# A change to a kernel

A Trainium2 kernel in Tile. Each change is traced through the code before it is run; then its result is given, and at the end why.

## The inputs

From the reference program:

~~~python
kernel_name = 'mk_gnn_preln_d1_gnn_r8_da88e5'
~~~

The reference program's inputs, by name, type and shape:

~~~text
x: float32 [12500, 128]
src: int32 [412500]
dst: int32 [412500]
edge_attr_64: float32 [412500, 64]
L0_gnn_Wn: float32 [128, 128]
L0_gnn_bn: float32 [128]
L0_gnn_Wq: float32 [128, 128]
L0_gnn_bq: float32 [128]
L0_gnn_Wk: float32 [128, 128]
L0_gnn_bk: float32 [128]
L0_gnn_Wv: float32 [128, 128]
L0_gnn_bv: float32 [128]
L0_gnn_We: float32 [64, 128]
L0_gnn_be: float32 [128]
L0_gnn_A1: float32 [384, 128]
L0_gnn_b1: float32 [128]
L0_gnn_A2: float32 [128, 8]
L0_gnn_b2: float32 [8]
L0_gnn_gamma: float32 [128]
L0_gnn_beta: float32 [128]
~~~

## The kernel

This version passes the check below. Parts that the changes do not touch are left out, as marked.

~~~python
from contextlib import ExitStack
from itertools import chain
import concourse.bass as bass
import concourse.tile as tile
from concourse import mybir
from concourse.bass import ds, ts
from concourse.masks import make_identity
from concourse._compat import with_exitstack
FP = mybir.dt.float32
BF = mybir.dt.bfloat16
F16 = mybir.dt.float16
I32 = mybir.dt.int32
U8 = mybir.dt.uint8
F8 = mybir.dt.float8e4
AF = mybir.ActivationFunctionType
ALU = mybir.AluOpType
AX = mybir.AxisListType
ET = mybir.EngineType
PSUM = bass.MemoryType.PSUM
DRAM = bass.MemoryType.DRAM
P = 128
D = 128
DE = 64
H = 8
EPS = 1e-5
SLOPE = 0.2
SUPER = 8
WIN = 42
QUAD = 4
UNIT = (2, 3, 4)
RING = 72
RROWS = 20
UNIT_TILES = 12
LANES = 8
QBLOCKS = 12
TABS = 3
OUT = 128
STR = 5
DIG = 10
PIECE = 100
ROW = 2 * D + 1
MARK = 2048.0
MAGIC = float(3 << 22)
NGRP = 4
AHEAD_GRP = 6
NB = 4
FIRST = 1
BEHIND = 3
AHEAD = 140
LEAD = 4
SURE = 3.75
CHUNKS = ((57, 4), (43, 4), (43, 4), (43, 3), (33, 3), (33, 3), (33, 3), (33, 3), (33, 3), (33, 3), (19, 2))
BECAUSE = "worked out within these bounds on the chip"
def _ceil(a, b):
    return -(-a // b)
def interleave(*jobs):
    jobs = [[g, max(n, 1), 0] for g, n in jobs]
    while jobs:
        job = min(jobs, key=lambda j: (j[2] + 0.5) / j[1])
        try:
            next(job[0])
            job[2] += 1
        except StopIteration:
            jobs.remove(job)
def some_steps(job, n):
    for _ in range(n):
        next(job, None)
        yield
class Later:
    def __init__(self):
        self.now = 0
        self.todo = {}
    def after(self, steps, job):
        self.todo.setdefault(self.now + steps, []).append(job)
    def step(self):
        self.now += 1
        for job in self.todo.pop(self.now, []):
            job()
    def rest(self):
        while self.todo:
            self.step()
            yield
@with_exitstack
def kernel_body(ctx: ExitStack, tc: tile.TileContext, n_edges, x, src, dst, ea, w_nv, w_qt, w_kt,
                    w_et, a1, a2, rows, cols, b2, out):
    nc = tc.nc
    NP = x.shape[0]
    NTN = NP // P
    NT = src.shape[1]
    NG = NT // SUPER
    NBIN = DIG * DIG
    assert NTN <= NBIN <= OUT and 2 * 5 * DIG <= NBIN and NG <= 512 and NP >= WIN
    chunks = []
    g0 = 0
    whole = sum(n for n, _ in CHUNKS)
    for i, (n, _) in enumerate(CHUNKS):
        n = NG - g0 if i == len(CHUNKS) - 1 else max(1, round(NG * n / whole))
        chunks.append((g0, n))
        g0 += n
    NC = len(chunks)
    means = [(min((g0 + n) * SUPER * P, n_edges) - g0 * SUPER * P) / NTN for g0, n in chunks]
    tiles_of = []
    for c in reversed(range(NC)):
        mean = sum(means[c:])
        needed = mean + SURE * mean ** 0.5 - P * sum(tiles_of)
        tiles_of.insert(0, max(_ceil(int(needed) + 1, P), CHUNKS[c][1]))
    chunks = [(g0, n, t, NTN * t) for (g0, n), t in zip(chunks, tiles_of)]
    unit_of = [max(u for u in UNIT if u == UNIT[0] or u * t <= UNIT_TILES) for t in tiles_of]
    units_in = [_ceil(NTN, u) for u in unit_of]
    sizes = [max(t for _, _, _, t in chunks[c::TABS]) * P for c in range(TABS)]
    assert all(chunks[c][3] * P == sizes[c] for c in range(TABS)) and all(u in UNIT for u in unit_of)
    base_of = [sum(sizes[:c % TABS]) for c in range(NC)]
    most_cols = max(n for _, n, _, _ in chunks) * SUPER
    spare = sum(sizes)
    assert all((n * SUPER) % (8 * STR) in (0, *range(LANES, 8 * STR)) for _, n, _, _ in chunks)
    from_slot = []
    carried = 0
    for c in range(TABS):
        mean = means[c] + carried
        carried = max(0, mean - tiles_of[c] * P)
        from_slot.append(min(tiles_of[c] * P, 8 * int((mean - SURE * mean ** 0.5) / 8)))
        assert 0 <= tiles_of[c] * P - from_slot[c] <= 2 * P
    room = [from_slot[c] if c < TABS else tiles_of[c] * P for c in range(NC)]
    most_tiles = max(u * t for u, t in zip(unit_of, tiles_of))
    NU = max(units_in)
    def quads_of(ct, nb):
        apart = [(s * ct + a, s * ct + min(a + QUAD, ct)) for s in range(nb) for a in range(0, ct, QUAD)]
        whole = [(a, min(a + QUAD, nb * ct)) for a in range(0, nb * ct, QUAD)]
        return apart if len(apart) == len(whole) else whole
    units = []
    start = 0
    for c, (_, _, ct, _) in enumerate(chunks):
        un = unit_of[c]
        nq = len(quads_of(ct, un))
# ... lines 135 to 144 left out
    const = ctx.enter_context(tc.tile_pool(name="const", bufs=1))
    keep = ctx.enter_context(tc.tile_pool(name="keep", bufs=1))
    dram = ctx.enter_context(tc.tile_pool(name="dram", bufs=1, space=DRAM))
    hn_tab = dram.tile([NP, D], FP, name="hn_tab")
    q_tab = dram.tile([NP, 3 * D], BF, name="q_tab")
    kv_tab = dram.tile([NP, 6 * D], BF, name="kv_tab")
    off_d = dram.tile([NT, P], U8, name="off_d")
    pl_d = dram.tile([4 * most_tiles, P], U8, name="pl_d")
    qrow_d = dram.tile([P, NT], I32, name="qrow_d")
    flag_d = dram.tile([P, NT], FP, name="flag_d")
    tab = dram.tile([spare + 8 * STR * P, ROW], FP, name="tab")
    late = ctx.enter_context(tc.tile_pool(name="late", bufs=1))
# ... lines 157 to 160 left out
    def wait_for(ins, other, reason):
        tc.add_manual_dep(ins, other.name, mybir.DependencyInfo(mybir.DependencyClass.Sync, mybir.DependencyReason.DATA),
                          reason=reason)
    def clear_ends(c):
        size = chunks[c][2] * P
        k = size - from_slot[c]
        for b in range(NTN if k > 0 else 0):
            at = base_of[c] + (b + 1) * size
            i = nc.sync.dma_start(out=tab[at - k:at, :].rearrange("(p j) r -> p (j r)", j=2), in_=blank[0:k // 2, :])
            for other in chain(*sent[:c]):
                tc.declare_no_dep(i.ins, other, reason="edges of the chunks before take no slot that is zeroed")
            ends_of[c].append(i.ins)
            yield
    ident = const.tile([P, P], FP, name="ident")
    make_identity(nc, ident)
    ident_b = const.tile([P, P], BF, name="ident_b")
    nc.vector.tensor_copy(ident_b, ident)
    ones = const.tile([P, P], FP, name="ones")
    nc.vector.memset(ones, 1.0)
    scratch = ExitStack()
    once = scratch.enter_context(tc.tile_pool(name="once", bufs=1))
    first = once.tile([P, P], FP, name="first")
# ... lines 183 to 186 left out
    first_b = const.tile([P, P], F16, name="first_b")
    nc.vector.tensor_copy(first_b, first)
    rest_b = const.tile([P, P], F16, name="rest_b")
    nc.vector.tensor_sub(rest_b, ones, first)
    def iota(name, n, base, step, mult, kind=FP, p=P, pattern=None):
        i = once.tile([p, n], I32, name=name + "_i")
        nc.gpsimd.iota(i, pattern=pattern or [[step, n]], base=base, channel_multiplier=mult)
        f = const.tile([p, n], kind, name=name)
        nc.vector.tensor_copy(f, i)
        return f
    slot_of = [iota(f"slot_of{c}", ct, 0, 1, ct) for c, (_, _, ct, _) in enumerate(chunks)]
    filled = [late.tile([P, NTN], FP, name=f"filled{c}") for c in range(4)]
    carry = [late.tile([P, NTN], FP, name=f"carry{c}") for c in range(2)]
    hole = late.tile([P, 8], FP, name="hole")
    hole_i = late.tile([P, 8], I32, name="hole_i")
    zeros = late.tile([P, ROW], FP, name="zeros")
    nc.vector.memset(zeros, 0.0)
    shift_of = [late.tile([P, 1], FP, name=f"shift_of{c}") for c in range(2)]
    iota_f = iota("iota_f", P, 1, 1, 0)
    bins_f = iota("bins_f", NBIN, 0, 1, 0)
    bins_b = const.tile([P, NBIN, STR], BF, name="bins_b")
# ... lines 208 to 212 left out
    rows_in = const.tile([STR * DIG, DIG], FP, name="rows_in")
# ... lines 214 to 216 left out
    same = const.tile([STR * DIG, STR], FP, name="same")
    first_row = once.tile([STR * DIG, 1], FP, name="first_row")
# ... lines 219 to 221 left out
    third = const.tile([P, 1], FP, name="third")
# ... lines 223 to 227 left out
    a2_sb = const.tile([P, 32], FP, name="a2_sb")
    nc.vector.memset(a2_sb, 0.0)
    nc.scalar.dma_start(out=a2_sb[:, :H], in_=a2)
    b2_all = const.tile([P, H + 1], FP, name="b2_all")
    bend, line = (1.0 - SLOPE) / 2.0, (1.0 + SLOPE) / (1.0 - SLOPE)
# ... lines 233 to 235 left out
    w_ea = const.tile([P, 2, D], FP, name="w_ea")
    pools = [ctx.enter_context(tc.tile_pool(name="count", bufs=2)), ctx.enter_context(tc.tile_pool(name="plan", bufs=1)),
             ctx.enter_context(tc.tile_pool(name="ps_c", bufs=1, space=PSUM))]
    beside = []
    def pools_of(c):
        return beside if c == 1 else pools
    ps_t = ctx.enter_context(tc.tile_pool(name="ps_t", bufs=1, space=PSUM))
    t_bank = ps_t.tile([P, 512], FP, name="t_bank")
    with tc.tile_pool(name="bias_row", bufs=1) as bp:
        b2_row = bp.tile([1, 32], FP, name="b2_row")
# ... lines 246 to 252 left out
    beta3 = const.tile([3, D], BF, name="beta3")
# ... lines 254 to 256 left out
    place1 = keep.tile([P, NT], U8, name="place1")
    block = keep.tile([P, NT], U8, name="block")
    base_i = keep.tile([1, NG], I32, name="base_i")
    trips = keep.tile([1, NC + 1], I32, name="trips")
    left = keep.tile([P, 1], FP, name="left")
    nc.vector.memset(left, 0.0)
    t_end = n_edges // P
    live = keep.tile([P, NT - t_end + 1], FP, name="live")
    slots = {}
    bounds = {}
    def index(c):
        g0, n, _, _ = chunks[c]
        t0, m = g0 * SUPER, n * SUPER
        raw_src, raw_dst = (xp.tile([P, most_cols], I32, name=name)[:, :m] for name in ("raw_src", "raw_dst"))
        nc.sync.dma_start(out=raw_src, in_=src[:, t0:t0 + m])
        nc.sync.dma_start(out=raw_dst, in_=dst[:, t0:t0 + m])
        yield
        whole, f, offset = (xp.tile([P, most_cols + STR], FP, name=name)[:, :m] for name in ("whole", "f", "offset"))
        nc.vector.tensor_scalar(whole, raw_src, 0.5, 1.0 / NTN, op0=ALU.add, op1=ALU.mult)
        nc.vector.tensor_scalar(whole, whole, -0.5, MAGIC, op0=ALU.add, op1=ALU.add)
        yield
        nc.vector.tensor_scalar(place1[:, t0:t0 + m], whole, -MAGIC, 1.0, op0=ALU.add, op1=ALU.add)
        nc.vector.tensor_scalar(whole, whole, -MAGIC, None, op0=ALU.add)
        yield
        nc.vector.scalar_tensor_tensor(f, whole, -float(NTN), raw_src, op0=ALU.mult, op1=ALU.add)
        yield
        head = xp.tile([1, NG], FP, name="head")
        nc.vector.tensor_tensor(head[:, :n], raw_dst[0:1, :].rearrange("p (g k) -> p g k", k=SUPER)[:, :, 0],
                                bounds["all"][:, g0:g0 + n], op=ALU.min)
        nc.vector.tensor_copy(base_i[:, g0:g0 + n], head[:, :n])
        nc.tensor.matmul(t_bank[:, :n], lhsT=ones[0:1, :], rhs=head[:, :n], start=True, stop=True)
        yield
        nc.vector.tensor_sub(offset.rearrange("p (g k) -> p g k", k=SUPER), raw_dst.rearrange("p (g k) -> p g k", k=SUPER),
                             t_bank[:, :n].unsqueeze(2).to_broadcast([P, n, SUPER]))
        yield
        nc.vector.scalar_tensor_tensor(raw_src, f, float(P), whole, op0=ALU.mult, op1=ALU.add)
        inside = xp.tile([P, most_cols + STR], FP, name="whole")[:, :m]
        nc.vector.tensor_scalar(inside, offset, 0.0, None, op0=ALU.is_ge)
        yield
        nc.scalar.dma_start(out=qrow_d[:, t0:t0 + m], in_=raw_src)
        nc.vector.scalar_tensor_tensor(inside, offset, float(WIN), inside, op0=ALU.is_lt, op1=ALU.mult)
        yield
        if t0 + m > t_end:
            at = max(t_end, t0)
            nc.vector.tensor_mul(inside[:, at - t0:], inside[:, at - t0:], live[:, at - t_end:t0 + m - t_end])
        nc.vector.tensor_scalar(inside, inside, -float(OUT), float(OUT), op0=ALU.mult, op1=ALU.add)
        nc.vector.tensor_add(block[:, t0:t0 + m], f, inside)
        yield
        nc.vector.tensor_scalar(offset, offset, -1.0, float(WIN), op0=ALU.max, op1=ALU.min)
        nc.vector.tensor_scalar(offset, offset, 1.0, None, op0=ALU.add)
        yield
        for k, at in enumerate(range(0, m, QUAD * P)):
            w = min(QUAD * P, m - at)
            for j in range(_ceil(w, P)):
                r = min(P, w - j * P)
                nc.tensor.transpose(t_bank[:r, ts(j, P)], offset[:, at + j * P:at + j * P + r], ident)
            yield
            off_t = xp.tile([P, QUAD, P], U8, name=f"off_t{k % 2}")
            j = w // P
            if j > 0:
                nc.scalar.activation(off_t[:, 0:j, :], t_bank[:, 0:j * P].rearrange("p (j e) -> p j e", j=j), AF.Copy)
                nc.scalar.dma_start(out=off_d[t0 + at:t0 + at + j * P, :].rearrange("(j p) e -> p j e", p=P), in_=off_t[:, 0:j, :])
            if w > j * P:
                r = w - j * P
                nc.scalar.activation(off_t[:r, j, :], t_bank[:r, ts(j, P)], AF.Copy)
                nc.scalar.dma_start(out=off_d[t0 + at + j * P:t0 + at + w, :], in_=off_t[:r, j, :])
            yield
    def index_steps(c):
        return 12 + 2 * _ceil(chunks[c][1] * SUPER, QUAD * P)
    def whole_run():
        if t_end < NT:
            e_i = xp.tile([P, NT - t_end], I32, name="e_i")
            nc.gpsimd.iota(e_i, pattern=[[P, NT - t_end]], base=t_end * P, channel_multiplier=1)
            nc.vector.tensor_scalar(live[:, :NT - t_end], e_i, float(n_edges), None, op0=ALU.is_lt)
        bound_i = xp.tile([1, NG], I32, name="bound_i")
        nc.gpsimd.iota(bound_i, pattern=[[AHEAD, NG]], base=FIRST * NB * P - BEHIND * AHEAD - WIN, channel_multiplier=0)
        bounds["all"] = xp.tile([1, NG], FP, name="bound")
        nc.vector.tensor_scalar(bounds["all"], bound_i, float(NP - WIN), None, op0=ALU.min)
# ... lines 335 to 337 left out
    def count(c):
        g0, n, _, _ = chunks[c]
        cp, ip, ps_c = pools_of(c)
        hist = ps_c.tile([P, 512], FP, name="run")
# ... lines 342 to 346 left out
        for p0 in range(first_tile, last_tile, piece):
            w = min(piece, last_tile - p0)
            deep = ip.tile([P, piece if c == 0 else NBIN * STR // 2], FP, name="f" if c == 0 else "deep")
# ... lines 350 to 352 left out
            hi = cp.tile([P, piece], BF, name="hi")
# ... lines 354 to 356 left out
            lo = ip.tile([P, piece], BF, name="lo")
# ... lines 358 to 361 left out
            for t0 in range(0, w, wide):
                groups = _ceil(min(wide, w - t0), STR)
                if c == 0:
                    both = [xp.tile([P, wide * DIG], F16, name=f"one{i}_{t0 // wide % 2}") for i in range(2)]
                else:
                    one = cp.tile([P, NBIN, STR], F16, name="one").rearrange("p a b -> p (a b)")
# ... lines 368 to 382 left out
        below[c] = so = pools_of(c)[1].tile([STR * DIG, STR + 1, DIG], FP, name="below")
# ... lines 384 to 389 left out
    def plan(c):
        ct = chunks[c][2]
        _, ip, ps_c = pools_of(c)
        bank = ps_c.tile([P, 512], FP, name="run")
        tens = ip.tile([P, NBIN * STR // 2], FP, name="deep")[:STR * DIG, 0:NBIN]
# ... lines 395 to 399 left out
        least = ip.tile([P, 2], FP, name="least")
# ... lines 401 to 418 left out
        some = values(trips[0:1, c:c + 1], ET.Pool, 1)[0]
# ... lines 420 to 432 left out
    def values(row, engine, high):
        return nc.values_load_multi_w_load_instructions(
            row, engines=[engine], min_val=0, max_val=high, skip_runtime_bounds_check_because=BECAUSE)[1]
    def place_slots(c):
        g0, n, ct, tiles = chunks[c]
# ... lines 438 to 440 left out
        slots[c] = [late.tile([P, batch], I32, name=f"slots{c % 2}_{k}") for k in range(_ceil(nt, batch))]
        flags = {}
        first_none = max(0, t_end - g0 * SUPER)
        run = ps_c.tile([P, 512], FP, name="run")
        strips = run[:, :STR * NBIN].rearrange("p (b s) -> p b s", s=STR)
        half = DIG // 2
        for a in range(0, DIG, half):
            tens = ip.tile([P, NBIN * STR // 2], FP, name="deep")[:STR * DIG, :]
# ... lines 449 to 460 left out
        def select(t0):
            m = min(STR, nt - t0)
            if t0 % batch == 0:
                w = min(batch, nt - t0)
                near[:] = [cp.tile([P, batch], BF, name="near")]
                nc.vector.tensor_copy(near[0][:, :w], block[:, g0 * SUPER + t0:g0 * SUPER + t0 + w])
            one = cp.tile([P, NBIN, STR], F16, name="one")
            nc.vector.tensor_tensor(
                one[:, :, :m], bins_b[:, :, :m],
                near[0][:, t0 % batch:t0 % batch + m].unsqueeze(1).to_broadcast([P, NBIN, m]), op=ALU.is_equal)
            ones_of[t0] = one[:, :, :m]
        def add(t0, matrix):
            o = ones_of[t0]
            nc.tensor.matmul(strips[:, :, :o.shape[2]], lhsT=matrix, rhs=o, start=False, stop=False, skip_group_check=True)
        to_put = []
        def put_flags():
            for t0, t1, rank in to_put:
                nc.sync.dma_start(out=flag_d[:, g0 * SUPER + t0:g0 * SUPER + t1], in_=rank[:, :t1 - t0])
            to_put.clear()
        def settle(t0, t1):
# ... lines 481 to 485 left out
            rank = cp.tile([P, 8 * STR], FP, name="rank")
# ... lines 487 to 489 left out
            to = cp.tile([P, 8 * STR], FP, name="to")
            if c < NC - 1:
                nxt = chunks[c + 1][2] * P
                far = cp.tile([P, 8 * STR], FP, name="far")
# ... lines 494 to 506 left out
            some = cp.tile([P, 1], FP, name="some")
# ... lines 508 to 511 left out
        for t0 in range(0, nt, STR):
# ... lines 513 to 518 left out
            if t0 == done:
                flags[t0] = cp.tile([P, batch], FP, name="num")
            if t0 + STR < nt:
                select(t0 + STR)
            num = flags[done][:, t0 - done:t0 - done + m]
            nc.vector.tensor_reduce(num, strips[:, :NTN, :m].rearrange("p b m -> p m b"), AX.X, ALU.max)
            if t0 + m - done == batch or t0 + m == nt:
                settle(done, t0 + m)
            yield
        put_flags()
    def ready(c):
        yield from count(c)
        yield from plan(c)
        yield from place_slots(c)
    def ready_steps(c):
        nt = chunks[c][1] * SUPER
        return _ceil(nt, (8 if c == 0 else 5) * STR) + 4 + 2 * _ceil(nt, STR)
    def ready_planned():
        return _ceil(chunks[0][1] * SUPER, 8 * STR) + 3
    def ready_enough():
        return ready_steps(0) - 2 * _ceil(chunks[0][1] * SUPER, STR) + 2 * 8 + 1
    def nodes():
        xts, hns, partss, rests, tpos, hTs, means, sqs, rs, mp = {}, {}, {}, {}, {}, {}, {}, {}, {}, {}
        size = {b: min(NB, NTN - b * NB) for b in range(_ceil(NTN, NB))}
        def load(b):
            n = size[b]
            xts[b] = np_.tile([P, NB, D], FP, name="xt")
            nc.sync.dma_start(out=xts[b][:, :n, :], in_=x_c[:, b * NB:b * NB + n, :])
        def centre(b):
            n, y = size[b], xts[b][:, :size[b], :]
            mean = np_.tile([P, NB], FP, name="mean_n")
            nc.vector.tensor_reduce(mean[:, :n], y, AX.X, ALU.add)
            nc.vector.tensor_scalar(mean[:, :n], mean[:, :n], 1.0 / D, None, op0=ALU.mult)
            nc.vector.tensor_sub(y, y, mean[:, :n].unsqueeze(2).to_broadcast([P, n, D]))
        def square(b):
            n = size[b]
            sqs[b] = np_.tile([P, NB, D], FP, name="sq_n")
            nc.scalar.activation(sqs[b][:, :n, :], xts[b][:, :n, :], AF.Square)
        def spread(b):
            n = size[b]
            var = np_.tile([P, NB], FP, name="var_n")
            nc.vector.tensor_reduce(var[:, :n], sqs.pop(b)[:, :n, :], AX.X, ALU.add)
            rs[b] = np_.tile([P, NB], FP, name="rstd_n")
            nc.vector.tensor_scalar(rs[b][:, :n], var[:, :n], 1.0 / D, EPS, op0=ALU.mult, op1=ALU.add)
        def root(b):
            nc.scalar.activation(rs[b][:, :size[b]], rs[b][:, :size[b]], AF.Sqrt)
        def scale(b):
            n, y = size[b], xts[b][:, :size[b], :]
            r = rs.pop(b)
            nc.vector.reciprocal(r[:, :n], r[:, :n])
            nc.vector.tensor_mul(y, y, r[:, :n].unsqueeze(2).to_broadcast([P, n, D]))
        def turn(b):
            tpos[b] = tps.tile([P, NB, P], FP, name="tp")
            xt = xts.pop(b)
            for j in range(size[b]):
                nc.tensor.transpose(tpos[b][:, j, :], xt[:, j, :], ident)
        def relu(b):
            n = size[b]
            hTs[b] = np_.tile([P, NB, P], FP, name="hT")
            nc.scalar.activation(hTs[b][:, :n, :], tpos.pop(b)[:, :n, :], AF.Relu)
            hns[b] = np_.tile([P, NB, D], FP, name="hn")
            partss[b] = np_.tile([P, NB, 3, 3 * D], BF, name="parts")
        def project(b, j):
            mp[b, j] = mps.tile([P, 4, D], FP, name="mp")
            flat = mp[b, j].rearrange("p a d -> p (a d)")
            nc.tensor.matmul(flat, lhsT=hTs[b][:, j, :], rhs=w_all.rearrange("p a d -> p (a d)"), start=True, stop=False,
                             skip_group_check=True)
            nc.tensor.matmul(flat, lhsT=once3, rhs=bias3, start=False, stop=True, skip_group_check=True)
        def keep_h(b, j):
            nc.vector.tensor_copy(hns[b][:, j, :], mp[b, j][:, 0, :])
        def upper(b, j):
            nc.scalar.activation(partss[b][:, j, 0, :], mp[b, j][:, 1:4, :].rearrange("p a d -> p (a d)"), AF.Copy)
        def lower(b, j):
            rests[b, j] = rest = np_.tile([P, 3 * D], FP, name="rest")
            nc.vector.tensor_sub(rest, mp.pop((b, j))[:, 1:4, :].rearrange("p a d -> p (a d)"), partss[b][:, j, 0, :])
        def middle(b, j):
            nc.scalar.activation(partss[b][:, j, 1, :], rests[b, j], AF.Copy)
        def lowest(b, j):
            nc.vector.tensor_sub(partss[b][:, j, 2, :], rests.pop((b, j)), partss[b][:, j, 1, :])
        def store(b):
            t0, n = b * NB, size[b]
            parts = partss.pop(b)[:, :n]
            for s in range(3):
                i = nc.sync.dma_start(out=kv_c[:, t0:t0 + n, ts(s, 2 * D)], in_=parts[:, :, s, D:])
                for other in win_loads:
                    tc.declare_no_dep(i.ins, other, reason="windows before lie in nodes that were done by then")
            nc.scalar.dma_start(out=hn_c[:, t0:t0 + n, :], in_=hns.pop(b)[:, :n, :])
            for s in range(3):
                nc.scalar.dma_start(out=q_c[:, t0:t0 + n, ts(s, D)], in_=parts[:, :, s, 0:D])
            stored[0] += n
        when = {}
        def at(t, order, job, *args):
            when.setdefault(t, []).append((order, len(when.get(t, ())), job, args))
        for b in size:
            t = 28 * b
            at(t - 52, 9, load, b)
            for k, job in enumerate((centre, square, spread, root, scale)):
                at(t - 16 + 2 * k, 8, job, b)
            at(t - 5, 0, turn, b)
            at(t - 3, 0, relu, b)
            for j in range(size[b]):
# ... lines 620 to 622 left out
                at(u + 4, 5, keep_h, b, j)
                at(u + 5, 5, lower, b, j)
                at(u + 7, 4, middle, b, j)
                at(u + 9, 5, lowest, b, j)
            at(t + 35, 7, store, b)
        for t in range(min(when), max(when) + 1):
            for _, _, job, args in sorted(when.get(t, []), key=lambda j: j[:2]):
                job(*args)
            yield
    stored = [0]
    node_at = [0, 28 * _ceil(NTN, NB) + 35 - 2 * LEAD]
    acc = ctx.enter_context(tc.tile_pool(name="acc", bufs=1)).tile([P, NTN, D], FP, name="acc")
    most = late.tile([P, 1], FP, name="most")
    sums = late.tile([P, 1], FP, name="sums")
    less_of = [late.tile([P, NU], FP, name=f"less_of{c}") for c in range(2)]
    nothing = late.tile([P, 1], FP, name="nothing")
    nc.vector.memset(nothing, 1e30)
    sums_of = [late.tile([P, NU], FP, name=f"sums_of{c}") for c in range(2)]
    def sum_chunk(c, most_in):
        last = units_in[c] - 1
        less = less_of[c % 2][:, 0:last + 1]
        most_in = most_in[:, 0:last + 1]
        nc.scalar.activation(most_in, less, AF.Exp, bias=less[:, last:last + 1], scale=-1.0)
        if c > 0:
            fade = late.tile([P, 1], FP, name="fade_sums")
            old = units_in[c - 1] - 1
            nc.scalar.activation(fade, less_of[1 - c % 2][:, old:old + 1], AF.Exp, bias=less[:, last:last + 1], scale=-1.0)
        mine = sums_of[c % 2][:, 0:last + 1]
        nc.vector.tensor_mul(mine, mine, most_in)
        part = late.tile([P, 1], FP, name="part_sums")
# ... lines 653 to 655 left out
    def newest(top_of, old, new, pool):
        top = pool.tile([P, 1], FP, name="top")
        nc.vector.tensor_reduce(top, top_of, AX.X, ALU.max)
        nc.tensor.transpose(t_bank[0:1, 0:P], top, ident)
        top1 = pool.tile([1, 1], FP, name="top1")
        nc.vector.tensor_reduce(top1, t_bank[0:1, 0:P], AX.X, ALU.max)
        nc.tensor.matmul(t_bank[:, 0:1], lhsT=ones[0:1, :], rhs=top1, start=True, stop=True)
        shift = pool.tile([P, 2], FP, name="shift")
# ... lines 664 to 666 left out
        fade = pool.tile([P, 1], FP, name="fade")
        nc.scalar.activation(fade, shift[:, 1:2], AF.Exp, bias=shift[:, 0:1], scale=1.0)
        return fade, shift[:, 0:1]
    rring = ctx.enter_context(tc.tile_pool(name="pr", bufs=1)).tile([P, RROWS, ROW], FP, name="row")
    main = ctx.enter_context(ExitStack())
    p2 = main.enter_context(tc.tile_pool(name="p2", bufs=3))
    p1 = main.enter_context(tc.tile_pool(name="p1", bufs=2))
    ps_row = main.enter_context(tc.tile_pool(name="ps_row", bufs=2, space=PSUM))
    xp = setup.enter_context(tc.tile_pool(name="index", bufs=1))
    indexing = index(0)
    next(indexing)
    whole_run()
    np_ = setup.enter_context(tc.tile_pool(name="nodes", bufs=2))
    node_steps = nodes()
    for _ in range(15):
        next(node_steps)
    weights = setup.enter_context(tc.tile_pool(name="weights", bufs=1))
    blank = weights.tile([P, 2 * ROW], FP, name="blank")
    nc.vector.memset(blank, 0.0)
    w_all = weights.tile([P, 4, D], FP, name="w_all")
    bias_all = weights.tile([P, 4, D], FP, name="bias_all")
    bias3 = weights.tile([3, 4 * D], BF, name="bias3")
    once3 = weights.tile([3, P], BF, name="once3")
    nc.vector.memset(once3, 1.0)
    with tc.tile_pool(name="prep", bufs=1) as prep, tc.tile_pool(name="prep_ps", bufs=1, space=PSUM) as pps:
        row_bc = prep.tile([P, 3, D], FP, name="row_bc")
# ... lines 693 to 696 left out
        a1_sb = prep.tile([P, 3, D], FP, name="a1_sb")
        nc.sync.dma_start(out=a1_sb, in_=a1.rearrange("(s p) d -> p s d", p=P))
        wt = prep.tile([P, 3, D], FP, name="wt")
        for i, w in enumerate((w_qt, w_kt, w_et)):
            nc.sync.dma_start(out=wt[:, i, :], in_=w)
        col = prep.tile([P, 3], FP, name="col")
        nc.sync.dma_start(out=col, in_=cols)
        fold = pps.tile([P, 4, D], FP, name="fold")
# ... lines 705 to 709 left out
        colb = prep.tile([P, 3, P], FP, name="colb")
        for i in range(3):
            nc.vector.tensor_copy(colb[:, i, :], col[:, i:i + 1].to_broadcast([P, P]))
        bias_ps = pps.tile([P, D], FP, name="bias_ps")
# ... lines 714 to 719 left out
        mean = prep.tile([P, 4], FP, name="mean_w")
# ... lines 721 to 725 left out
        beta = prep.tile([1, D], FP, name="beta")
        beta_parts = prep.tile([1, 3, D], BF, name="beta_parts")
        nc.scalar.dma_start(out=beta, in_=rows[4:5, :])
        bias_parts = prep.tile([1, 3, 4 * D], BF, name="bias_parts")
# ... lines 730 to 740 left out
    tps = setup.enter_context(tc.tile_pool(name="t_ps", bufs=1, space=PSUM))
    mps = setup.enter_context(tc.tile_pool(name="m_ps", bufs=2, space=PSUM))
    beside += [setup.enter_context(tc.tile_pool(name="count1", bufs=2)), setup.enter_context(tc.tile_pool(name="plan1", bufs=1)),
               setup.enter_context(tc.tile_pool(name="ps_c1", bufs=1, space=PSUM))]
    def nodes_for(g):
        while stored[0] * P < min(NP, FIRST * NB * P + AHEAD * (g - BEHIND)):
            next(node_steps)
    def first_nodes():
        while stored[0] < FIRST * NB and next(node_steps, 0) is None:
            yield
    first_ready = ready(0)
    for _ in indexing:
# ... lines 753 to 757 left out
    def scatter(c, g, k, row):
        g0 = chunks[c][0]
        m = min(P, n_edges - (g * SUPER + k) * P)
        if m > 0:
# ... lines 762 to 772 left out
            if t == 0:
# ... lines 774 to 776 left out
                for other in ends_of[c] if c < TABS else ():
                    wait_for(i.ins, other, "zeros are written before edges")
            sent[c].append(i.ins)
    halves = SUPER // 2
    loaded = [-1]
    taken = [0]
    def next_bank(c):
        taken[0] += 1
        if c > 0 and taken[0] % 3 == 0:
            return t_bank
        return ps_row.tile([P, 512], FP, name="row_ps")
    def first_stage():
# ... lines 789 to 793 left out
        def load(g):
# ... lines 795 to 797 left out
            ea_g = p2.tile([P, halves * P], FP, name="ea_t")
# ... lines 799 to 801 left out
            kv = p2.tile([3 * WIN, 2 * D], BF, name="kv")
# ... lines 803 to 805 left out
            offs = p2.tile([3 * WIN, SUPER * P], U8, name="offs")
# ... lines 807 to 809 left out
        def select(g):
            ea_g, kv, offs = got[g]
            sel = p1.tile([3 * WIN, SUPER * P], F8, name="sel")
            for k in range(2):
                part = ts(k, halves * P)
                nc.vector.tensor_scalar(sel[:, part], offs[:, part], third[:3 * WIN, :], None, op0=ALU.is_equal, saturate=False)
            got[g] = ea_g, kv, sel
        def evict(g, k, bank):
            at = (g * halves + k) * 2 % RROWS
            row = rring[:, at:at + 2, :]
            if k % 2 == 0:
                nc.scalar.activation(rring[:, at:at + 4, 0:1].rearrange("p (k b) r -> p k (b r)", b=2),
                                     place1[:, g * SUPER:(g + 1) * SUPER].rearrange("p (b k) -> p k b", b=2)[:, k:k + 2, :],
                                     AF.Copy)
            nc.scalar.activation(row[:, :, 1:ROW], bank, AF.Copy)
            for b in range(2):
                scatter(chunk_of[g], g, b * halves + k, row[:, b, :])
# ... lines 827 to 849 left out
    def second_stage():
        rows_of, qws, plss, state = {}, {}, {}, {}
        held = pb.tile([P, RING, ROW], FP, name="rows_of")
        held_q = pb.tile([P, QBLOCKS, 3 * D], BF, name="qw")
        state["s_ps"] = ps_s.tile([P, 512], FP, name="s_ps")
        nc.vector.memset(state["s_ps"], 0.0)
        def load(i):
# ... lines 857 to 866 left out
            for other in chain(sent[c][-2 * LANES:], holes_of[c][-2 * LANES:]):
                wait_for(got.ins, other, "a block's edges are in the table before it is read")
            loads_of[c].append(got.ins)
        def load_q(i):
            b, nb = units[i]["b"], units[i]["nb"]
            qws[i] = held_q[:, q_place[i]:q_place[i] + nb, :]
            nc.sync.dma_start(out=qws[i], in_=q_tab.rearrange("(p t) d -> p t d", p=P)[:, b:b + nb, :])
        def places(i):
            n = units[i]["n"]
            state["turned", i] = bank = next_bank(units[i]["c"] + 1)
            nc.tensor.transpose(bank[:n, 0:P], rows_of[i][:, 0:n, 0:1].rearrange("p j r -> p (j r)"), ident)
        def put_places(i):
            n = units[i]["n"]
            plT = p3.tile([most_tiles, P], U8, name=f"plT{i % 2}")
            nc.scalar.activation(plT[:n, :], state.pop(("turned", i))[:n, 0:P], AF.Copy)
            at = i % 4 * most_tiles
            queue = nc.sync if units[i]["c"] == NC - 1 else nc.scalar
            queue.dma_start(out=pl_d[at:at + n, :], in_=plT[:n, :])
        def spread_places(i):
            n = units[i]["n"]
            plss[i] = p1.tile([P, most_tiles * P], U8, name="pls")
            at = i % 4 * most_tiles
            nc.sync.dma_start(out=plss[i][:, 0:n * P], in_=pl_d[at:at + n, :].rearrange("t e -> (t e)").unsqueeze(0)
                              .to_broadcast([P, n * P]))
        def select(i):
            n = units[i]["n"] * P
            size = QUAD * P if units[i]["c"] < NC - 1 else n
            sel = p1.tile([P, most_tiles * P], F8, name="sel_q")
            for a in range(0, n, size):
                b = min(a + size, n)
                nc.vector.tensor_scalar(sel[:, a:b], plss[i][:, a:b], part1, None, op0=ALU.is_equal, saturate=False)
            plss[i] = sel
        def turn(i, q):
            a, b = units[i]["quads"][q]
            ct = units[i]["ct"]
            h_ps = ps_h.tile([P, QUAD * P], FP, name="h_ps")
# ... lines 903 to 911 left out
        def steep(i, q):
            a, b = units[i]["quads"][q]
            m = b - a
            h_ps = state.pop((i, q))[:, 0:m * P]
            low = p3.tile([P, QUAD * P], FP, name="low")[:, 0:m * P]
            nc.scalar.activation(low, h_ps, AF.Copy, scale=SLOPE)
            nc.vector.tensor_max(rows_of[i][:, a:b, 1:D + 1],
                                 h_ps.rearrange("p (j e) -> p j e", j=m), low.rearrange("p (j e) -> p j e", j=m))
        def heads_of(i):
            n = units[i]["n"]
            for r in range(4):
                nc.tensor.matmul(state["s_ps"][32 * r:32 * (r + 1), 0:n * 32].rearrange("p (t e) -> p t e", t=n), lhsT=a2_sb,
                                 rhs=rows_of[i][:, 0:n, 1 + 32 * r:1 + 32 * (r + 1)], start=True, stop=True,
                                 skip_group_check=True)
        def by_slot(i):
            n = 32 * units[i]["n"]
            state["zt"] = p3.tile([P, most_tiles * 32], FP, name="zt")
            nc.vector.transpose(state["zt"][:, 0:n], state["s_ps"][:, 0:n])
        def scores(i):
            w = units[i]
            c, b, nb, ct, n = w["c"], w["b"], w["nb"], w["ct"], w["n"]
            none = ps.tile([P, most_tiles], FP, name="none")[:, 0:n]
            nc.vector.tensor_tensor(none.rearrange("p (u j) -> p u j", u=nb), slot_of[c].unsqueeze(1).to_broadcast([P, nb, ct]),
                                    filled[c % 4][:, b:b + nb].unsqueeze(2).to_broadcast([P, nb, ct]), op=ALU.is_ge)
            summed = ps.tile([P, most_tiles], FP, name="summed")[:, 0:n]
# ... lines 937 to 940 left out
            state["score", i] = score = ps.tile([P, most_tiles], FP, name="score")
            state["top"] = ps.tile([P, 1], FP, name="top_of")
            nc.vector.tensor_tensor_reduce(score[:, 0:n], summed, none, 1.0, -3e38, op0=ALU.add, op1=ALU.max,
                                           accum_out=state["top"])
        def spread_top(i):
            nc.tensor.matmul(state["s_ps"][:, 0:P], lhsT=state["top"].to_broadcast([P, P]), rhs=ident, is_transpose=True,
                             start=True, stop=True, skip_group_check=True)
        def before(i):
            return less_of[units[i - 1]["c"] % 2][:, units[i - 1]["u"]:units[i - 1]["u"] + 1] if i > 0 else nothing
        def greatest(i):
            c, u = units[i]["c"], units[i]["u"]
            nc.vector.tensor_scalar(state["s_ps"][:, 0:P], state["s_ps"][:, 0:P], -1.0, before(i), op0=ALU.mult, op1=ALU.min,
                                    accum_out=less_of[c % 2][:, u:u + 1])
        def pieces(i):
            w = units[i]
            old = unit_of[w["c"] - 1]
            return w["b"] // old, (w["b"] + w["nb"] - 1) // old - w["b"] // old + 1
        def exponentials(i):
            c, u, n = units[i]["c"], units[i]["u"], units[i]["n"]
            score = state["score", i][:, 0:n]
            less = less_of[c % 2][:, u:u + 1]
            nc.scalar.activation(score, score, AF.Exp, bias=less, accum_out=sums_of[c % 2][:, u:u + 1])
            if c > 0:
                u0, k = pieces(i)
                state["fade", i] = ps.tile([P, UNIT[-1]], FP, name="fade_of")
                nc.scalar.activation(state["fade", i][:, 0:k], less_of[1 - c % 2][:, u0:u0 + k], AF.Exp, bias=less, scale=-1.0)
        def add_weights(c):
            sum_chunk(c, p3.tile([P, NU], FP, name="most_in"))
        def weights(i, q):
            state["w", i, q] = ws = []
            a, b = units[i]["quads"][q]
            for t in range(a, b):
                w = pw.tile([P, P], FP, name="w")
                ws.append(w)
                if units[i]["c"] == NC - 1 and t == b - 1:
                    state["peak", i, q] = w, t
                    continue
                nc.vector.tensor_scalar(w, iota_f, rows_of[i][:, t, 0:1], state["score", i][:, t:t + 1],
                                        op0=ALU.is_equal, op1=ALU.mult)
        def peaks(i, q):
            w, t = state.pop(("peak", i, q))
            nc.scalar.activation(w, iota_f, AF.Abs, bias=rows_of[i][:, t, 0:1], scale=-1.0)
            nc.scalar.activation(w, w, AF.Relu, bias=state["score", i][:, t:t + 1], scale=-4.0)
        def products(i, q):
            ct = units[i]["ct"]
            if q == 0:
                state["o_ps"] = ps_o.tile([P, 512], FP, name="o_ps")
            for t, w in enumerate(state.pop(("w", i, q)), units[i]["quads"][q][0]):
                nc.tensor.matmul(state["o_ps"][:, ts(t // ct, D)], lhsT=w, rhs=rows_of[i][:, t, D + 1:ROW], start=t == 0,
                                 stop=t % ct == ct - 1, skip_group_check=True)
# ... lines 991 to 1005 left out
        plan_of = {}
        def at(when, turn_, job, *args):
            plan_of.setdefault(when, []).append((turn_, len(plan_of[when]) if when in plan_of else 0, job, args))
        for i, w in enumerate(units):
# ... lines 1010 to 1042 left out
    def ring(size, length, done):
        place, owner, free = [], [None] * size, []
        for i, w in enumerate(units):
            at = place[-1] + length(units[i - 1]) if i else 0
            if at + length(w) > size:
                at = 0
            place.append(at)
            free.append(max((done(units[j]) for j in owner[at:at + length(w)] if j is not None), default=None))
            owner[at:at + length(w)] = [i] * length(w)
        return place, free
# ... lines 1053 to 1060 left out
    def load_at(i):
        return load_times[i]
    def all_sums():
        nu, un = units_in[NC - 1], unit_of[NC - 1]
        most_in = late.tile([P, NU], FP, name="most_in")
        most_of = late.tile([P, nu, un], FP, name="most_of")
        nc.vector.tensor_scalar(most, less_of[(NC - 1) % 2][:, nu - 1:nu], -1.0, None, op0=ALU.mult)
        sum_chunk(NC - 1, most_in)
        nc.vector.tensor_copy(most_of, most_in[:, 0:nu].unsqueeze(2).to_broadcast([P, nu, un]))
        return most_of.rearrange("p u b -> p (u b)")[:, 0:NTN]
    def count_left():
        nc.tensor.matmul(t_bank[:, 0:1], lhsT=ones, rhs=left, start=True, stop=True)
        nc.vector.tensor_scalar(trips[:, NC:NC + 1], t_bank[0:1, 0:1], 0.0, None, op0=ALU.is_gt)
    flag_of = []
    def any_left():
        flag_of.append(nc.values_load(trips[0:1, NC:NC + 1], min_val=0, max_val=1, skip_runtime_bounds_check_because=BECAUSE))
        yield
    def other_edges(most_of):
        with tc.tile_pool(name="others", bufs=1) as op, tc.tile_pool(name="others_ps", bufs=1, space=PSUM) as ops_:
            for arm in tc.Switch(flag_of[0], 2):
                if arm == 0:
                    continue
                with tc.For_i(0, NG, 1) as g:
                    b2_bc = op.tile([P, H], FP, name="b2_bc")
                    nc.sync.dma_start(out=b2_bc, in_=b2.to_broadcast([P, H]))
                    nc.vector.tensor_scalar(b2_bc, b2_bc, bend / H, None, op0=ALU.mult)
                    ea_t = op.tile([P, halves * P], FP, name="ea_t")
                    nc.sync.dma_start(out=ea_t, in_=ea.rearrange("g p f -> p g f")[:, ds(g, 1), :].rearrange("p a f -> p (a f)"))
                    to = op.tile([P, SUPER], I32, name="to_n")
                    nc.sync.dma_start(out=to, in_=dst[:, ds(g * SUPER, SUPER)])
                    qrow = op.tile([P, SUPER], I32, name="qrow_n")
                    nc.sync.dma_start(out=qrow, in_=qrow_d[:, ds(g * SUPER, SUPER)])
                    flag = op.tile([P, SUPER], FP, name="flag")
                    nc.sync.dma_start(out=flag, in_=flag_d[:, ds(g * SUPER, SUPER)])
                    qf = op.tile([P, SUPER], FP, name="qf")
                    nc.vector.tensor_copy(qf, qrow)
                    blk = op.tile([P, SUPER], FP, name="blk")
# ... lines 1098 to 1101 left out
                    pl = op.tile([P, SUPER], FP, name="pl")
                    nc.vector.scalar_tensor_tensor(pl, blk, -float(P), qf, op0=ALU.mult, op1=ALU.add)
                    row_f = op.tile([P, SUPER], FP, name="row_f")
# ... lines 1105 to 1107 left out
                    z = op.tile([P, SUPER, H], FP, name="z_n")
                    v = op.tile([P, SUPER, D], FP, name="v_n")
                    for k in range(SUPER):
                        kv = op.tile([P, 6 * D], BF, name="kv_n")
                        nc.gpsimd.indirect_dma_start(out=kv, out_offset=None, in_=kv_tab[:, :],
                                                     in_offset=bass.IndirectOffsetOnAxis(ap=to[:, k:k + 1], axis=0))
                        qr = op.tile([P, 3 * D], BF, name="qr")
                        nc.gpsimd.indirect_dma_start(out=qr, out_offset=None, in_=q_tab[:, :],
                                                     in_offset=bass.IndirectOffsetOnAxis(ap=qrow[:, k:k + 1], axis=0))
                        whole = op.tile([P, 2 * D], FP, name="whole_n")
# ... lines 1118 to 1124 left out
                        bank = ops_.tile([P, 512], FP, name="bank")
# ... lines 1126 to 1128 left out
                        low = op.tile([P, D], FP, name="low_n")
                        nc.vector.tensor_scalar(low, hid, SLOPE, None, op0=ALU.mult)
                        nc.vector.tensor_max(hid, hid, low)
                        bank = ops_.tile([P, 512], FP, name="bank")
                        nc.tensor.transpose(bank[:, 0:P], hid, ident)
                        hT = op.tile([P, P], FP, name="hT_n")
                        nc.vector.tensor_copy(hT, bank[:, 0:P])
                        bank = ops_.tile([P, 512], FP, name="bank")
# ... lines 1137 to 1139 left out
                    sc = op.tile([P, SUPER], FP, name="sc")
                    nc.vector.tensor_reduce(sc, z, AX.X, ALU.add)
                    nc.vector.tensor_scalar(sc, sc, 1.0 / bend, None, op0=ALU.mult)
                    none = op.tile([P, SUPER], FP, name="none_n")
                    nc.vector.tensor_scalar(none, flag, 1e30, -1e30, op0=ALU.mult, op1=ALU.add)
                    nc.vector.tensor_add(sc, sc, none)
                    fade, shift = newest(sc, most, most, op)
                    nc.scalar.activation(sc, sc, AF.Exp, bias=shift, scale=1.0)
                    part = op.tile([P, 1], FP, name="part_n")
                    nc.vector.tensor_reduce(part, sc, AX.X, ALU.add)
                    nc.vector.scalar_tensor_tensor(sums, sums, fade, part, op0=ALU.mult, op1=ALU.add)
                    nc.vector.tensor_scalar(most_of, most_of, fade, None, op0=ALU.mult)
                    nc.vector.tensor_mul(acc, acc, most_of.unsqueeze(2).to_broadcast([P, NTN, D]))
                    nc.vector.memset(most_of, 1.0)
                    nc.vector.tensor_mul(v, v, sc.unsqueeze(2).to_broadcast([P, SUPER, D]))
                    with tc.For_i(0, NTN, 1) as b:
                        here = op.tile([P, SUPER], FP, name="here")
                        nc.vector.tensor_tensor(here, blk, bins_f[:, ds(b, 1)].to_broadcast([P, SUPER]), op=ALU.is_equal)
                        bank = ops_.tile([P, 512], FP, name="bank")
                        for k in range(SUPER):
                            w = op.tile([P, P], FP, name="w_n")
# ... lines 1161 to 1164 left out
    x_v, hn_v, out_v = (v.rearrange("(p t) d -> p t d", p=P) for v in (x, hn_tab, out))
    groups = [(t0, min(NGRP, NTN - t0)) for t0 in range(0, NTN, NGRP)]
    tiles = []
    spare_rows = rring.rearrange("p j r -> p (j r)")
    early = RROWS * ROW // (2 * NGRP * D)
    def fetch(k, pair):
        t0, n = groups[k]
        tiles.append(pair)
        xt, hn = pair
        nc.sync.dma_start(out=hn, in_=hn_v[:, t0:t0 + n, :])
        nc.sync.dma_start(out=xt, in_=x_v[:, t0:t0 + n, :])
    def fetch_early():
        for k in range(early):
            at = 2 * NGRP * D * k
            fetch(k, [spare_rows[:, at + i * NGRP * D:at + (i + 1) * NGRP * D].rearrange("p (t d) -> p t d", t=NGRP)
                      for i in range(2)])
            yield
    second = second_stage()
    ends = [load_at(first_unit[c]) - LEAD for c in range(NC)]
    ends.append(2 * (units[-1]["start"] + units[-1]["nq"]) + units[-1]["lag"])
    first = first_stage()
    for c in range(NC + 1):
        jobs = []
        if c == NC:
            count_left()
# ... lines 1190 to 1192 left out
        if c < NC:
            jobs.append((some_steps(first, chunks[c][1] * halves + (c == NC - 1)), chunks[c][1] * halves))
        if c > 0:
            n = ends[c] - ends[c - 1]
            idle = LEAD if c == 1 else 0
            if c == NC:
                jobs.append((fetch_early(), early + 2))
            jobs.append((chain(some_steps(second, n - 8), any_left(), some_steps(second, 8)) if c == NC else
                         chain(iter([None] * idle), some_steps(second, n - idle)), n))
        if c == 0:
            jobs.append((first_ready, (ready_steps(0) - ready_enough()) * 6 // 5))
            jobs.append((chain(index(1), ready(1), *(index(k) for k in range(2, NC))),
                         ready_steps(1) + sum(index_steps(k) for k in range(1, NC))))
        elif c + 1 < NC:
            jobs.append((ready(c + 1), ready_steps(c + 1)))
        if c == 0:
            jobs.append((chain(*(clear_ends(k) for k in range(1, TABS))), (TABS - 1) * NTN))
        if c == 0:
            with tc.manual_schedule(engines={ET.PE, ET.DVE, ET.Activation, ET.SP}):
                interleave(*jobs)
                for _ in node_steps:
                    pass
            setup.close()
            pb = main.enter_context(tc.tile_pool(name="pb", bufs=1))
            ps = main.enter_context(tc.tile_pool(name="ps", bufs=5))
            pq = main.enter_context(tc.tile_pool(name="pq", bufs=4))
            pw = main.enter_context(tc.tile_pool(name="pw", bufs=8))
            p3 = main.enter_context(tc.tile_pool(name="p3", bufs=1))
            ps_h = main.enter_context(tc.tile_pool(name="ps_h", bufs=2, space=PSUM))
            ps_s = main.enter_context(tc.tile_pool(name="ps_s", bufs=1, space=PSUM))
            ps_o = main.enter_context(tc.tile_pool(name="ps_o", bufs=1, space=PSUM))
        else:
            with tc.manual_schedule(engines={ET.PE, ET.DVE, ET.Activation, ET.SP}):
                interleave(*jobs)
        if c < TABS:
            clear_holes(c)
    assert next(second, None) is None
    main.close()
    with tc.tile_pool(name="last", bufs=1, reuse_waits="tile") as lp:
        gamma = lp.tile([P, D], FP, name="gamma")
        ones3 = lp.tile([3, P], BF, name="ones3")
        nc.vector.memset(ones3, 1.0)
        def fetch_late(k):
            fetch(k, [lp.tile([P, NGRP, D], FP, name=f"{v}{k}")[:, :groups[k][1], :] for v in ("xt", "hn")])
# ... lines 1237 to 1245 left out
        rinv = lp.tile([P, 1], FP, name="rinv")
        nc.vector.reciprocal(rinv, t_bank[:, 0:1])
        nc.vector.tensor_scalar(part_of, part_of, rinv, None, op0=ALU.mult)
        var = lp.tile([P, NTN], FP, name="var")
        with tc.tile_pool(name="out_ps", bufs=5, space=PSUM) as ops_:
            for k, ((t0, n), (xt, hn)) in enumerate(zip(groups, tiles)):
# ... lines 1252 to 1255 left out
                bank = ops_.tile([P, NGRP, D], FP, name="out_ps")[:, :n, :]
# ... lines 1257 to 1270 left out
                nc.tensor.matmul(flat, lhsT=ident, rhs=y.rearrange("p t d -> p (t d)"), start=False, stop=True,
                                 skip_group_check=True)
                nc.scalar.activation(xt, bank, AF.Copy)
                nc.sync.dma_start(out=out_v[:, t0:t0 + n, :], in_=xt)
def kernel(x, src, dst, edge_attr_64, **weights):
# ... lines 1276 to 1283 left out
    def columns(v):
        return np.ascontiguousarray(np.pad(v, (0, edges - e)).reshape(edges // P, P).T)
# ... lines 1286 to 1302 left out
    ins = [nc.dram_tensor(f"in_{k}", a.shape, mybir.dt.from_np(a.dtype), kind="ExternalInput").ap()
           for k, a in arrays.items()]
    out = nc.dram_tensor("out", (nodes, D), FP, kind="ExternalOutput").ap()
# ... lines 1306 to 1310 left out
~~~

## The check

Each version is built for the chip and then run in the instruction-level simulator with its race detector on. The run must end, and the outputs must be finite and agree with the reference within bounds. A version can fail by a data race, a semaphore race, a deadlock, NaN or inf, wrong values, a read of memory that it has not written, or a refusal by the build. The simulator fills memory that was never written with NaN and refuses most reads of bytes that still belong to an earlier tile. Tile gives a tile its slot at its first write; tiles of one tag take their slots in the order in which the code first writes them, while other ready work may be reordered; a deadlock over slots is found when the kernel is built.

## Change 1, to the kernel above

~~~diff
--- before.py
+++ after.py
@@ -53,7 +53,7 @@
 BECAUSE = "worked out within these bounds on the chip"
 def _ceil(a, b):
     return -(-a // b)
-def interleave(*jobs):
+def mixed(*jobs):
     jobs = [[g, max(n, 1), 0] for g, n in jobs]
     while jobs:
         job = min(jobs, key=lambda j: (j[2] + 0.5) / j[1])
@@ -62,6 +62,11 @@
             job[2] += 1
         except StopIteration:
             jobs.remove(job)
+            continue
+        yield
+def interleave(*jobs):
+    for _ in mixed(*jobs):
+        pass
 def some_steps(job, n):
     for _ in range(n):
         next(job, None)
@@ -585,7 +590,7 @@
                              skip_group_check=True)
             nc.tensor.matmul(flat, lhsT=once3, rhs=bias3, start=False, stop=True, skip_group_check=True)
         def keep_h(b, j):
-            nc.vector.tensor_copy(hns[b][:, j, :], mp[b, j][:, 0, :])
+            nc.scalar.activation(hns[b][:, j, :], mp[b, j][:, 0, :], AF.Copy)
         def upper(b, j):
             nc.scalar.activation(partss[b][:, j, 0, :], mp[b, j][:, 1:4, :].rearrange("p a d -> p (a d)"), AF.Copy)
         def lower(b, j):
@@ -612,25 +617,25 @@
         for b in size:
             t = 28 * b
             at(t - 52, 9, load, b)
-            for k, job in enumerate((centre, square, spread, root, scale)):
-                at(t - 16 + 2 * k, 8, job, b)
+            for before, job in ((20, centre), (18, square), (15, spread), (11, root), (8, scale)):
+                at(t - before, 8, job, b)
             at(t - 5, 0, turn, b)
             at(t - 3, 0, relu, b)
             for j in range(size[b]):
                 u = t + 7 * j
                 at(u, 3, project, b, j)
                 at(u + 3, 4, upper, b, j)
-                at(u + 4, 5, keep_h, b, j)
-                at(u + 5, 5, lower, b, j)
-                at(u + 7, 4, middle, b, j)
-                at(u + 9, 5, lowest, b, j)
-            at(t + 35, 7, store, b)
+                at(u + 4, 4, keep_h, b, j)
+                at(u + 6, 5, lower, b, j)
+                at(u + 10, 4, middle, b, j)
+                at(u + 13, 5, lowest, b, j)
+            at(t + 36, 7, store, b)
         for t in range(min(when), max(when) + 1):
             for _, _, job, args in sorted(when.get(t, []), key=lambda j: j[:2]):
                 job(*args)
             yield
     stored = [0]
-    node_at = [0, 28 * _ceil(NTN, NB) + 35 - 2 * LEAD]
+    node_at = [0, 28 * _ceil(NTN, NB) + 36 - 2 * LEAD]
     acc = ctx.enter_context(tc.tile_pool(name="acc", bufs=1)).tile([P, NTN, D], FP, name="acc")
     most = late.tile([P, 1], FP, name="most")
     sums = late.tile([P, 1], FP, name="sums")
@@ -1201,8 +1206,9 @@
                          chain(iter([None] * idle), some_steps(second, n - idle)), n))
         if c == 0:
             jobs.append((first_ready, (ready_steps(0) - ready_enough()) * 6 // 5))
-            jobs.append((chain(index(1), ready(1), *(index(k) for k in range(2, NC))),
-                         ready_steps(1) + sum(index_steps(k) for k in range(1, NC))))
+            others = sum(index_steps(k) for k in range(2, NC))
+            jobs.append((chain(index(1), mixed((ready(1), ready_steps(1)), (chain(*(index(k) for k in range(2, NC))), others))),
+                         index_steps(1) + ready_steps(1) + others))
         elif c + 1 < NC:
             jobs.append((ready(c + 1), ready_steps(c + 1)))
         if c == 0:
~~~

### Trace

1. The diff, in order.
 - `interleave` becomes a generator, `mixed`, plus a wrapper that drains it; no buffers.
 - `keep_h` moves from the Vector engine to the Scalar engine: reads PSUM tag `mp`, writes SBUF tag `hn`.
 - Node times: centre/square/spread/root/scale go from t-16,-14,-12,-10,-8 to t-20,-18,-15,-11,-8; keep_h stays at u+4 but with order 4; lower u+5 to u+6, middle u+7 to u+10, lowest u+9 to u+13, store t+35 to t+36. Tags: `xt`, `mean_n`, `sq_n`, `var_n`, `rstd_n`, `mp`, `rest`, `parts`, `hn`.
 - `node_at` constant goes from 35 to 36.
 - The chunk-0 side job: `ready(1)` is now mixed with `index(2..NC-1)` instead of preceding all of them. Buffers: `t_bank`, the `xp` tags, the `beside` pools, `block`, `place1`.

2. `mixed` as Python. After `next(job[0])` succeeds it counts and reaches `yield`; on StopIteration it removes the job and hits `continue`. `job` is a list out of `jobs`, so the removal is valid. The `next` sits inside the `try`, so no StopIteration escapes the generator. `interleave` still runs all jobs to exhaustion through `for _ in mixed(*jobs)`. Nested use as a member of `chain` works, because `mixed` ends when both members end. The inner generators are unpacked at once by `*(...)`, so `k` is not late-bound. New local `others` is read only in the following lines; `before` in `nodes` is local to it, while the `before(i)` function lives in `second_stage`.

3. `keep_h` on the Scalar engine. Is the operand legal? The source is fp32 in PSUM, the destination fp32 in SBUF, both `[128, 128]`; the Trainium skill's PSUM page lets ScalarE read PSUM. `upper` already does the same kind of read with `AF.Copy`. At u+4 it follows `upper` at u+3 and precedes `lower` at u+6, where `mp.pop((b, j))` removes the entry; no KeyError. Could the Scalar read and Vector's `lower` hit one bank together? The tile's accesses from two engines are serialised by the framework's bank tracking. Closed.

4. Tag `mp`, two buffers. Project at u=0, last read `lower` at 6. Next projects are at 7 and 14; the tile at 14 takes the slot freed at 6. Across blocks u continues by 7 (28 = 4·7), so the same holds for the middle and last blocks.

5. Tag `rest`, two buffers. Tile j is written at u+6 and last read by `lowest` at u+13. Tile j+1 is first written at u+13, in the other slot, whichever of the two order-5 jobs goes first. Tile j+2 is written at u+20, after j's last reader. No tile waits on a reader traced later. `middle` at u+10 reads `rests[b, j]` before the pop at u+13. The order upper (3), lower (6), middle (10), lowest (13) keeps the residual chain. Values are unchanged.

6. `store` at t+36. The last `lowest` for j=3 is at t+21+13 = t+34, so all three parts exist. `hn` and `parts` have two buffers: block b is read at t+36, block b+1 first written at t+31 and t+32, block b+2 at t+59 and t+60. The third tile comes after the first one's store. `hT` is read up to t+21 and replaced at t+25. Closed.

7. Front half. Load t-52, centre t-20, square t-18, spread t-15, root t-11, scale t-8, turn t-5, in dependency order. `xt` with two buffers: block b+2 loads at t+4, after block b's `turn` at t-5. `sq_n` lives t-18 to t-15 and `rstd_n` t-15 to t-8, well under the period of 28. The 15 steps run before the pools `tps` and `mps` exist cover t = -52 to -38; centre of block 0 is at -20, so none needs a missing pool.

8. `node_at` and the window loads. Does a later store break `declare_no_dep`, which drops the order between stores and earlier window loads? `nodes_for(g)` advances `node_steps` until `stored[0] * P` reaches the bound, so it follows the count rather than the time; the bound `FIRST * NB * P - BEHIND * AHEAD - WIN` clamps the window to rows under that count. For g=3 the window starts at most at 512-42 and ends by 512, block 0's rows. The use of `node_at` and the call sites are in left-out lines. `next(node_steps)` there has no default, but the final store makes `stored` equal NTN, so exhaustion does not precede the condition. Closed on the printed lines.

9. The new interleaving: `t_bank`. `index` writes `t_bank[:, :n]` by a matmul, yields, then reads it in `tensor_sub`; likewise transposes, yield, then the Scalar copy. A step of `ready(1)` may now land in the gap. Would it overwrite `t_bank`? The printed accumulators of count, plan and place_slots are `ps_c.tile(..., name="run")`, and for c=1 that comes from `ps_c1`, a separate PSUM tile. Parts of these functions are left out. The printed neighbours give evidence: for c ≥ 1 `ready(c + 1)` already runs beside `places`, which can hold `t_bank` through `next_bank` until `put_places`, a separate job. No printed line of `ready` touches it, so the overwrite does not follow.

10. SBUF tags. `index` takes `raw_src`, `raw_dst`, `whole`, `f`, `offset`, `head`, `off_t0/1` from `xp` with one buffer. Only one index generator runs at a time, because `chain` keeps them sequential within the mix. `inside` reuses tag `whole` only after `scalar_tensor_tensor(raw_src, f, ..., whole)`, the last read. `ready(1)` takes its tiles from `beside`; the `xp` tiles `one{i}` in count belong to `c == 0`. Hence no one-buffer slot is requested while a reader traced later still holds it, and no slot cycle arises.

11. Data order. Does `ready(1)` start before its data? `index(1)` precedes `mixed` in the chain, so `block` and `place1` of chunk 1 are written. Index(2) and later write other columns, starting at `t0 = g0 * SUPER`. `index(2)` is finished before c=1 begins `ready(2)`, since `interleave` drains the chain; `setup.close()` also follows that drain. The weight is `index_steps(1) + ready_steps(1) + others`, the same total as before, so pacing changes only within the job.

12. Forecast. No fault emerges from the printed code. The riskiest new access is a `ready(1)` step inside the `t_bank` gap of `index`; it is closed by `hist = ps_c.tile([P, 512], FP, name="run")` with `beside` pools for c=1, and by the same stages later living beside `next_bank`. Residual doubt rests on left-out lines. A pass is expected.

Verdict before the run: it passes the check (chance of passing: 87 in 100).

### Result

The version passed the check. It also gave the right result on a Trainium2 chip.

## Why change 1 passed

A near version deadlocked:

~~~text
DeadlockException: Deadlock detected!
Tile raw_src_853 (needed by I-855, InstDMACopy from kernel.py::271) is waiting for a slot of tag 'raw_src' (without tag= or offset=, a tile's tag is its name) of pool 'index' (bufs=1); all of that tag's slots are held by raw_src_849.
If the tiles on a line above must be live at the same time, raise bufs= for their tag or give some of them another tag.
  line 1306, in kernel: with tile.TileContext(nc) as tc:
~~~

From that version to this one:

~~~diff
--- before.py
+++ after.py
@@ -54,5 +54,5 @@
 def _ceil(a, b):
     return -(-a // b)
-def interleave(*jobs):
+def mixed(*jobs):
     jobs = [[g, max(n, 1), 0] for g, n in jobs]
     while jobs:
@@ -63,4 +63,9 @@
         except StopIteration:
             jobs.remove(job)
+            continue
+        yield
+def interleave(*jobs):
+    for _ in mixed(*jobs):
+        pass
 def some_steps(job, n):
     for _ in range(n):
@@ -1202,6 +1207,7 @@
         if c == 0:
             jobs.append((first_ready, (ready_steps(0) - ready_enough()) * 6 // 5))
-            jobs.append((chain(index(1), ready(1)), index_steps(1) + ready_steps(1)))
-            jobs.append((chain(*(index(k) for k in range(2, NC))), sum(index_steps(k) for k in range(2, NC))))
+            others = sum(index_steps(k) for k in range(2, NC))
+            jobs.append((chain(index(1), mixed((ready(1), ready_steps(1)), (chain(*(index(k) for k in range(2, NC))), others))),
+                         index_steps(1) + ready_steps(1) + others))
         elif c + 1 < NC:
             jobs.append((ready(c + 1), ready_steps(c + 1)))
~~~

The easiest place to break is the job that advances the index generators. `index(c)` takes `raw_src`, `raw_dst`, `whole`, `f` and `offset` from `xp`, which has `bufs=1`, and uses `raw_src` until `nc.scalar.dma_start(out=qrow_d[:, t0:t0 + m], in_=raw_src)`, many yields after its load.

The near version had `chain(index(1), ready(1))` and `chain(*(index(k) for k in range(2, NC)))` as two jobs of one `interleave`. So `index(2)` could come to the first write of its `raw_src` while `index(1)` still had uses of its own to issue. The message fits this: `raw_src_853` waits for a slot of a `bufs=1` tag "held by raw_src_849". Likely these are the tiles of `index(2)` and `index(1)`; the message does not name the chunks. Under `tc.manual_schedule`, the later generator's work likely stood ahead of the releases it needed.

The passing line, `chain(index(1), mixed((ready(1), ready_steps(1)), (chain(...), others)))`, ends `index(1)` before `index(2)` starts, and the inner `chain` keeps the rest one at a time. Within that job only `ready(1)` runs beside an index; its printed tiles come from `beside`, save `slots` from `late`, and the `xp` tiles `one{i}` exist only for `c == 0`. The deciding rule, that tiles live together need as many slots in their tag, comes from the message.

The trace in hindsight. The forecast was right. Step 10 decided it: "Only one index generator runs at a time" is true of the passing nest, and it is what the near version broke.

One aside in step 6 is false: "`hT` is read up to t+21 and replaced at t+25". The pool `nodes` has `bufs=2`, so the tile at t+25 takes the other slot; block b's slot is reused at t+53. The conclusion stands. In step 10, "`ready(1)` takes its tiles from `beside`" is not quite true either: `place_slots` takes `slots` from `late`, a pool that no printed line of `index` uses, so nothing changes.

The numbers of steps 4, 5, 7 and 8 recount correctly. Step 9, on `t_bank`, rested on left-out parts of `count`, `plan` and `place_slots`, and step 8 on left-out call sites; the result settles both doubts for the simulator, and the right chip result agrees.

To carry over. When generators that share tags of a one-buffer pool are regrouped in an interleaver, check that no two of them can be part-way through at once, and that whatever runs beside them takes its tiles from another pool or under other tags.
